# A change to a kernel

A Trainium2 kernel in raw Bass. Each change is traced through the code before it is run; then its result is given, and at the end why.

## The inputs

From the reference program:

~~~python
kernel_name = 'mk_macaron_d2_jaxref_r8_976b86'
~~~

The reference program's inputs, by name, type and shape:

~~~text
L0_attn_x: float32 [2, 1024, 128]
L0_attn_Wi: float32 [256, 128]
L0_attn_bi: float32 [128]
L0_attn_Wf: float32 [256, 128]
L0_attn_bf: float32 [128]
L0_attn_Wg: float32 [256, 128]
L0_attn_bg: float32 [128]
L0_attn_Wo: float32 [256, 128]
L0_attn_bo: float32 [128]
L0_attn_Weg: float32 [128, 128]
L0_attn_beg: float32 [128]
L0_attn_gamma: float32 [128]
L0_attn_beta: float32 [128]
L0_ffn_Wqkv: float32 [6, 128, 3072]
L0_ffn_q_scale: float32 [6, 64]
L0_ffn_k_scale: float32 [6, 64]
L0_ffn_Wo: float32 [6, 1024, 128]
L0_ffn_ln_g: float32 [6, 128]
L0_ffn_ln_b: float32 [6, 128]
L0_ffn_W1: float32 [6, 128, 682]
L0_ffn_b1: float32 [6, 682]
L0_ffn_W2: float32 [6, 341, 128]
L0_ffn_b2: float32 [6, 128]
L1_attn_weight_qkv: float32 [128, 384]
L1_attn_out_w: float32 [128, 128]
L1_attn_out_b: float32 [128]
L1_ffn_wg1: float32 [128, 32]
L1_ffn_bg1: float32 [32]
L1_ffn_wg2: float32 [32, 40]
L1_ffn_bg2: float32 [40]
L1_ffn_We: float32 [20, 128, 128]
L1_ffn_be: float32 [20, 128]
~~~

## The kernel

This version passes the check below. Parts that the changes do not touch are left out, as marked.

~~~python
from contextlib import ExitStack
import numpy as np
import concourse.bass as bass
from concourse import mybir
F32 = mybir.dt.float32
F16 = mybir.dt.float16
BF16 = mybir.dt.bfloat16
I32 = mybir.dt.int32
ALU = mybir.AluOpType
ACT = mybir.ActivationFunctionType
AX = mybir.AxisListType
P = 128
B, T = 2, 1024
NT = T // P
DEPTH, HEADS, DH, WIN = 6, 16, 64, 32
# ... lines 16 to 33 left out
def rope_tables():
# ... lines 35 to 41 left out
    scale = (base[None, :] ** power[:, None]).astype(np.float32)
    scale = np.concatenate([scale, scale], -1)
    sign = np.where(np.arange(DH) < DH // 2, -1, 1).astype(np.float32)
    cos, sin = np.cos(freqs), np.sin(freqs) * sign
    inv = (np.float32(1.0) / scale).astype(np.float32)
    four = np.stack([cos * scale * np.float32(QK_SCALE), sin * scale * np.float32(QK_SCALE), cos * inv, sin * inv])
# ... lines 48 to 54 left out
def rsqrt_steps(dve, done, at, v, y, t, least, add, between={}):
# ... lines 56 to 63 left out
    step(dve.tensor_scalar(v, v, add, least, ALU.add, ALU.max))
    step(dve.tensor_scalar(y.bitcast(I32), v.bitcast(I32), 1, None, ALU.logical_shift_right))
    step(dve.tensor_scalar(y.bitcast(I32), y.bitcast(I32), -1.0, RSQRT_SEED, ALU.mult, ALU.add))
    for _ in range(3):
        step(dve.tensor_tensor(t, y, y, ALU.mult))
        step(dve.scalar_tensor_tensor(out=t, in0=t, scalar=-0.5, in1=v, op0=ALU.mult, op1=ALU.mult))
        step(dve.scalar_tensor_tensor(out=y, in0=t, scalar=1.5, in1=y, op0=ALU.add, op1=ALU.mult))
# ... lines 71 to 75 left out
def start_at_one(nc, sems):
    with nc.Block() as block:
        @block.sync
        def _(sp):
            for sem in sems:
                sp.sem_inc(sem, 1)
# ... lines 82 to 84 left out
    def sb(name, shape, dt=F32):
        return ctx.enter_context(nc.sbuf_tensor(name, shape, dt))
# ... lines 87 to 89 left out
    def sem(name):
        if not held:
            ctx.callback(give_back)
        held.append(nc.alloc_semaphore(name=name))
        return held[-1]
# ... lines 95 to 100 left out
        sb, ps, sem = scope(nc, ctx)
# ... lines 102 to 179 left out
def norm_phase(nc, c, name, src, dst, affine=None):
    NGR = B * NG
    with ExitStack() as ctx:
        sb, ps, sem = scope(nc, ctx)
# ... lines 184 to 194 left out
        with nc.Block() as block:
# ... lines 196 to 207 left out
            def _(dve):
# ... lines 209 to 220 left out
                for g in range(NGR):
                    for j in range(4):
                        dve.tensor_scalar(xn[:, g, j, :], tok[g][:, j, :], mv[:, g, j, 0:1],
                                          rstd[:, g * 4 + j:g * 4 + j + 1], ALU.subtract, ALU.mult).then_inc(xn_ready, 1)
            @block.scalar
            def _(act):
                for g, (b, s) in enumerate(place):
                    act.wait_ge(back_ready, g + 1)
                    if affine:
                        gain, offset = (c.cols[:, c.col[x]:c.col[x] + 1] for x in affine)
                        act.activation(dst[:, b, s:s + GT], back[g][:, :], ACT.Identity, bias=offset, scale=gain).then_inc(out_done, 1)
                    else:
                        act.copy(dst[:, b, s:s + GT], back[g][:, :]).then_inc(out_done, 1)
def attention_phase(nc, c, layer, nm):
# ... lines 235 to 257 left out
    with nc.Block() as block:
        @block.gpsimd
        def _(pool):
# ... lines 261 to 267 left out
            def stages(project, turn, attend, finish):
# ... lines 269 to 276 left out
                if turn:
                    b, t, n, later = turn
                    for i in range(2):
                        pool.wait_ge(s.t_ready, 4 * n + 2 * i + 2)
                        part = slice(i * INNER, (i + 1) * INNER)
                        pool.tensor_tensor(t1[:, part], t1[:, part], t2[:, part], ALU.add).then_inc(s.rot_sum, 1)
                    pool.wait_ge(s.newton, NEWTON * (n + 1))
                    for i in range(2):
                        pool.wait_ge(s.rot_sum, 2 * n + i + 1)
                        part = slice(i * INNER, (i + 1) * INNER)
                        pool.tensor_tensor(qview(t1[:, part]), qview(t1[:, part]),
                                           c.rnorm[:, i * HEADS:(i + 1) * HEADS].unsqueeze(2).to_broadcast([P, HEADS, DH]),
                                           ALU.mult).then_inc(s.scaled, 1)
# ... lines 290 to 398 left out
        def _(dve):
            def cosine(i, t, n):
                part = slice(i * INNER, (i + 1) * INNER)
                dve.tensor_tensor(qview(t1[:, part]), qview(qk[:, part]),
                                  c.rl[:, 2 * i, bass.ds(t * DH, DH)].unsqueeze(1).to_broadcast([P, HEADS, DH]),
                                  ALU.mult).then_inc(s.t_ready, 1)
            def sine(i, t, n):
                part = slice(i * INNER, (i + 1) * INNER)
                table = c.rl[:, 2 * i + 1, bass.ds(t * DH, DH)].rearrange("p (a d) -> p a d", a=2)
                dve.tensor_tensor(t2[:, part].rearrange("p (h a d) -> p h a d", a=2, d=DH // 2), swapped(qk[:, part]),
                                  table.unsqueeze(1).to_broadcast([P, HEADS, 2, DH // 2]),
                                  ALU.mult).then_inc(s.t_ready, 1)
            def stages(project, turn, attend, finish):
                if attend:
# ... lines 413 to 418 left out
                    dve.tensor_tensor(pr[:, :, :].rearrange("p (k a) j -> p a k j", a=2),
                                      sc.rearrange("p (a k j) -> p a k j", a=2, j=KEYS),
                                      c.mx[:, :].rearrange("p (a k) -> p a k", a=2).unsqueeze(3).to_broadcast([P, 2, PAIRS, KEYS]),
                                      ALU.subtract).then_inc(s.centred, 1)
                if project:
                    n = project[2]
                    for i in range(2):
                        dve.wait_ge(s.sq_done, 2 * n + i + 1)
                        dve.tensor_reduce(c.ssq[:, i * HEADS:(i + 1) * HEADS], qview(sq[:, i * INNER:(i + 1) * INNER]),
                                          AX.X, ALU.add).then_inc(s.ssq_done, 1)
                if finish:
                    b, t, n, _ = finish
                    dve.wait_ge(s.wo_done, n + 1)
                    dve.tensor_tensor(c.xB[:, b, bass.ds(PAD + t * P, P)], vo[:, 0:P],
                                      c.xA[:, b, bass.ds(PAD + t * P, P)], ALU.add).then_inc(s.x_done, 1)
                def row_sums():
                    if attend:
                        n = attend[2]
                        dve.wait_ge(s.exp_done, n + 1)
                        dve.tensor_reduce(c.rsum[:, :], pr[:, :, :], AX.X, ALU.add).then_inc(s.inverted, 1)
# ... lines 439 to 454 left out
                if attend:
# ... lines 456 to 460 left out
                    dve.tensor_tensor(c.On[:, :, :].rearrange("p (k a) d -> p a k d", a=2),
                                      vo.rearrange("p (a k d) -> p a k d", a=2, d=DH),
                                      c.rsum[:, :].rearrange("p (k a) -> p a k", a=2).unsqueeze(3).to_broadcast([P, 2, PAIRS, DH]),
                                      ALU.mult).then_inc(s.o_normed, 1)
                if project:
                    sine(1, project[1], project[2])
            for i in range(2):
                scale = c.qks[:, i, bass.ds(layer * DH, DH)]
                dve.tensor_tensor(c.rl[:, 2 * i, :].rearrange("p (t d) -> p t d", d=DH), c.rope[:, 2 * i, :, :],
                                  scale.unsqueeze(1).to_broadcast([P, NT, DH]), ALU.mult).then_inc(s.table, 1)
                other = c.qks[:, 2 + i, bass.ds(layer * DH, DH)]
                dve.tensor_tensor(c.rl[:, 2 * i + 1, :].rearrange("p (t d) -> p t d", d=DH), c.rope[:, 2 * i + 1, :, :],
                                  other.unsqueeze(1).to_broadcast([P, NT, DH]), ALU.mult).then_inc(s.table, 1)
# ... lines 474 to 477 left out
        def _(act):
            def stages(project, turn, attend, finish):
# ... lines 480 to 485 left out
                if attend:
                    n = attend[2]
                    act.wait_ge(s.centred, n + 1)
                    act.activation(pr[:, :, :], pr[:, :, :], ACT.Exp).then_inc(s.exp_done, 1)
# ... lines 490 to 524 left out
            act.activation(c.scrap[:, :], c.ones[:, 0:1], ACT.Exp).then_inc(s.table_load, 1)
# ... lines 526 to 535 left out
class TransformerSemaphores:
    def __init__(self, sem, nm):
# ... lines 538 to 559 left out
        self.f_out, self.f_x, self.f_cols, self.f_next = (
            sem(nm + "_f_out"), sem(nm + "_f_x"), sem(nm + "_f_cols"), sem(nm + "_f_next"))
        self.f_load = sem(nm + "_f_load")
def ffn_phase(nc, c, layer, nm):
# ... lines 564 to 568 left out
    with nc.Block() as block:
        @block.tensor
        def _(pe):
# ... lines 572 to 580 left out
            def expand(g, i):
# ... lines 582 to 585 left out
                gate, lin = pairs[q % 2]
                pe.matmul(gate[0:w, :], c.W1[:, FF + at:FF + at + w], c.fxnT[:, g % 2, :], start=True, stop=True).then_inc(s.f_h, 1)
                pe.matmul(lin[0:w, :], c.W1[:, at:at + w], c.fxnT[:, g % 2, :], start=True, stop=True).then_inc(s.f_h, 1)
            def contract(g):
# ... lines 590 to 592 left out
                last.then_inc(s.f_out, 1)
# ... lines 594 to 605 left out
        def _(dve):
# ... lines 607 to 622 left out
            def normalise(g):
                if g >= 2:
                    dve.wait_ge(s.f_turned, group0 + g - 1)
                for j in range(4):
                    n = 4 * g + j
                    dve.tensor_scalar(c.fxn[:, g % 2, j, :], rows[g][:, j * P:(j + 1) * P], c.fmv[:, n, 0:1], c.frstd[:, n:n + 1],
                                      ALU.subtract, ALU.mult).then_inc(s.f_xn, 1)
            def multiply(g, i):
# ... lines 631 to 633 left out
                dve.scalar_tensor_tensor(out=c.fh[0:w, g % 2, i, :], in0=pairs[q % 2][1][0:w, :], scalar=c.lcols[0:w, 3 + i:4 + i],
                                         in1=c.fg[0:w, i, :], op0=ALU.add, op1=ALU.mult).then_inc(s.f_prod, 1)
            def finish(g):
                b, at = place[g]
                dve.wait_ge(s.f_out, group0 + g + 1)
                dve.scalar_tensor_tensor(out=c.xA[:, b, PAD + at:PAD + at + GT], in0=rows[g], scalar=c.lcols[:, 2:3],
                                         in1=c.xB[:, b, PAD + at:PAD + at + GT], op0=ALU.add, op1=ALU.add).then_inc(s.f_x, 1)
# ... lines 641 to 652 left out
        def _(act):
            act.activation(c.scrap[:, :], c.ones[:, 0:1], ACT.Gelu).then_inc(s.f_load, 1)
            act.wait_ge(s.f_cols, layer + 1)
            def scale(g):
                act.wait_ge(s.f_turned, group0 + g + 1)
                if g >= 2:
                    act.wait_ge(s.f_h, 2 * chunk0 + 2 * NC * (g - 1))
                act.activation(c.fxnT[:, g % 2, :], rows[g], ACT.Identity, bias=c.lcols[:, 1:2], scale=c.lcols[:, 0:1]).then_inc(s.f_xnT, 1)
            def gelu(g, i):
                w, q = FFC[i][1], NC * g + i
                act.wait_ge(s.f_h, 2 * chunk0 + 2 * q + 1)
                if g > 0:
                    act.wait_ge(s.f_prod, chunk0 + q - NC + 1)
                act.activation(c.fg[0:w, i, :], pairs[q % 2][0][0:w, :], ACT.Gelu, bias=c.lcols[0:w, 6 + i:7 + i]).then_inc(s.f_gelu, 1)
            scale(0)
            for g in range(NGR):
                gelu(g, 0)
                gelu(g, 1)
                if g + 1 < NGR:
                    scale(g + 1)
                gelu(g, 2)
        @block.sync
        def _(sp):
            nxt = sp.snap((layer + 1) % (TEST.get("depth", DEPTH)))
            sp.dma_start(c.Wqkv[:, :], c.d["L0_ffn_Wqkv"][bass.ds(nxt, 1)].rearrange("l p n -> p (l n)")).then_inc(s.f_next, 16)
            sp.dma_start(c.Wo[:, :, :], c.d["L0_ffn_Wo"][bass.ds(nxt, 1)].rearrange("l (j p) n -> p (l j) n", p=P)).then_inc(s.f_next, 16)
            sp.wait_ge(s.f_next, 32 * (layer + 1))
            settle(sp, c)
def residual_phase(nc, c, name, scale):
    with ExitStack() as ctx:
        _, _, sem = scope(nc, ctx)
        done = sem(name)
        with nc.Block() as block:
            @block.vector
            def _(dve):
                for b in range(B):
                    dve.scalar_tensor_tensor(out=c.X[:, b, PAD:PAD + T], in0=c.xA[:, b, PAD:PAD + T], scalar=scale, in1=c.X[:, b, PAD:PAD + T],
                                             op0=ALU.mult, op1=ALU.add).then_inc(done, 1)
def transformer(nc, c, nm, dump=None):
    norm_phase(nc, c, nm + "n", c.X, c.xA)
    with ExitStack() as ctx:
        sb, ps, sem = scope(nc, ctx)
        c.rl = sb("rl" + nm, [P, 4, NT * DH])
        with ExitStack() as low:
            sb, ps, _ = scope(nc, low)
            c.xq = [sb(f"xq{b}" + nm, [P, P]) for b in range(B)]
            c.xs = [sb(f"xs{b}" + nm, [P, WIN + P]) for b in range(B)]
            c.t1, c.t2, c.sq = (sb(x + nm, [P, 2 * INNER]) for x in ("t1", "t2", "sq"))
            c.ssq, c.rnorm, c.ntmp = (sb(x + nm, [P, 2 * HEADS]) for x in ("ssq", "rnorm", "ntmp"))
            c.mx, c.rsum = (sb(x + nm, [P, HEADS]) for x in ("mx", "rsum"))
            c.QT = sb("QT" + nm, [P, PAIRS, P])
            c.Vw = sb("Vw" + nm, [P, NW, PAIRS * DH])
            c.On = sb("On" + nm, [P, HEADS, DH])
            c.probs = sb("probs" + nm, [P, HEADS, KEYS])
            c.PT, c.OT = (sb(x + nm, [P, PAIRS * P]) for x in ("PT", "OT"))
            c.fxs, c.fxnT = sb("fxs" + nm, [P, B, T]), sb("fxnT" + nm, [P, 2, GT])
            c.fxn = sb("fxn" + nm, [P, 2, 4, P])
            c.fg, c.fh = sb("fg" + nm, [P, 3, GT]), sb("fh" + nm, [P, 2, 3, GT])
            c.fstat, c.fmv = sb("fstat" + nm, [P, B * NT, 6]), sb("fmv" + nm, [P, B * NT, 2])
            c.fvar, c.frstd, c.ftmp = (sb(x + nm, [P, B * NT]) for x in ("fvar", "frstd", "ftmp"))
            c.lcols = sb("lcols" + nm, [P, LV])
            bank = ps("banks" + nm, [P, 8 * 512])
            c.qk_ps, c.vo_ps, c.sc_ps = bank[:, 0:2048], bank[:, 2048:3072], bank[:, 3072:4096]
            part = lambda i: bank[:, i * 512:(i + 1) * 512]
            c.row_ps = [part(i) for i in range(4)]
            c.h_ps = [(part(4), part(5)), (part(6), part(7))]
            c.sems[nm] = TransformerSemaphores(sem, nm)
            with nc.Fori(0, c.depth) as layer:
                attention_phase(nc, c, layer, nm)
                ffn_phase(nc, c, layer, nm)
    residual_phase(nc, c, nm + "res", 0.5)
GATES = ("i", "f", "o", "g")
EARLY_TERMS = [(0, 0), (1, 0), (2, 0), (0, 1), (1, 1)]
LAST_TERM = (0, 2)
MOST = 1e37
def recurrence_phase(nc, c):
    with ExitStack() as ctx:
        sb, ps, sem = scope(nc, ctx)
        Wg = sb("Wgates", [P, 4, 2, P])
        Wparts = sb("Wparts", [P, 3, 3, P], BF16)
        wrest = sb("wrest", [P, 3, P])
        bias = sb("gate_bias", [1, 4, P])
        Weg = sb("Weg", [P, P])
        hbuf = [sb(f"hbuf{i}", [P, B, CH]) for i in range(2)]
# ... lines 737 to 743 stand in the diff
        o_bank = [ps(f"o_bank{i}", [P, 512]) for i in range(2)]
        e_bank = ps("e_bank", [P, 512])
        w_in, zeroed, w_split = sem("r_w_in"), sem("r_zeroed"), sem("r_w_split")
        table_loaded, g_done, s_done, o_done, e_done = (
# ... lines 748 to 755 stand in the diff
        with nc.Block() as block:
            @block.sync
            def _(sp):
                for i, g in enumerate(GATES):
                    sp.dma_start(Wg[:, i, :, :], c.d[f"L0_attn_W{g}"].rearrange("(a p) n -> p a n", p=P)).then_inc(w_in, 16)
                    sp.dma_start(bias[:, i, :], c.d[f"L0_attn_b{g}"].rearrange("(a n) -> a n", a=1)).then_inc(w_in, 16)
                sp.dma_start(Weg[:, :], c.d["L0_attn_Weg"]).then_inc(w_in, 16)
                sp.wait_ge(w_in, 16 * 9)
            @block.gpsimd
            def _(pool):
                pool.memset(cn[:, :, :], 0.0).then_inc(zeroed, 1)
                pool.memset(hbuf[1][:, :, :], 0.0).then_inc(zeroed, 1)
                pool.memset(hparts[:, :, :], 0.0).then_inc(zeroed, 1)
            @block.vector
            def _(dve):
                dve.wait_ge(w_in, 16 * 9)
                W = Wg[:, 0:3, 1, :]
                dve.tensor_copy(Wparts[:, :, 0, :], W).then_inc(w_split, 1)
                dve.wait_ge(w_split, 1)
                dve.tensor_tensor(wrest[:, :, :], W, Wparts[:, :, 0, :], ALU.subtract).then_inc(w_split, 1)
                dve.wait_ge(w_split, 2)
                dve.tensor_copy(Wparts[:, :, 1, :], wrest[:, :, :]).then_inc(w_split, 1)
                dve.wait_ge(w_split, 3)
                dve.tensor_tensor(Wparts[:, :, 2, :], wrest[:, :, :], Wparts[:, :, 1, :], ALU.subtract).then_inc(w_split, 1)
        with nc.Block() as block:
            @block.tensor
            def _(pe):
                def project(j, at, which):
                    gate, part = which // 2, which % 2
                    if GATES[gate] in "go":
                        bank = g_bank if GATES[gate] == "g" else o_bank
                        out = bank[j][:, 0:CH * B].rearrange("p (s b) -> p b s", b=B)
                        first = part == 0
                    else:
                        out = s_bank[j][:, 0:CH * 2 * B].rearrange("p (s g b) -> p g b s", g=2, b=B)[:, gate]
                        first = which == 0
                    if part == 0:
                        lhsT, rhs = bias[0:1, gate, :], c.ones[0:1, 0:B * CH].rearrange("p (b s) -> p b s", b=B)
                    else:
                        lhsT, rhs = Wg[:, gate, 0, :], c.xA[:, :, bass.ds(at, CH)]
                    return pe.matmul(out, lhsT, rhs, start=first, stop=False, skip_group_check=True)
                def recur(out, gate, terms):
                    for w_part, h_part in terms:
                        last = pe.matmul(out, Wparts[:, gate, w_part, :], hparts[:, h_part, :], start=False,
                                         stop=(w_part, h_part) == LAST_TERM, skip_group_check=True)
                    return last
                for which in range(8):
                    project(0, PAD, which)
                with pe.Fori(0, CHUNKS // 2) as it:
                    for j in range(2):
                        for s in range(CH):
                            n = it * (2 * CH) + j * CH + s
                            h = hbuf[j][:, :, s - 1] if s else hbuf[1 - j][:, :, CH - 1]
                            i_out, f_out = (s_bank[j][:, (s * 2 + gate) * B:(s * 2 + gate + 1) * B] for gate in range(2))
                            o_out = o_bank[j][:, s * B:(s + 1) * B]
                            pe.wait_ge(h_ready, n + 1)
# ... lines 812 to 823 stand in the diff
                                project(1 - j, it * (2 * CH) + (PAD + (j + 1) * CH), s // 2)
            @block.scalar
            def _(act):
                act.activation(c.scrap[:, :], c.ones[:, 0:1], ACT.Exp).then_inc(table_loaded, 1)
                with act.Fori(0, CHUNKS // 2) as it:
                    for j in range(2):
                        for s in range(CH):
# ... lines 831 to 841 stand in the diff
            @block.vector
            def _(dve):
                with dve.Fori(0, CHUNKS // 2) as it:
                    for j in range(2):
                        for s in range(CH):
# ... lines 847 to 864 stand in the diff
                            dve.wait_ge(fno_done, n + 1)
# ... lines 866 to 871 stand in the diff
                            dve.reciprocal(rn[:, :], no[:, :]).then_inc(rn_done, 1)
                            dve.wait_ge(c_done, n + 1)
                            dve.wait_ge(rn_done, n + 1)
                            h = hbuf[j][:, :, s]
                            dve.tensor_tensor(h, cn[:, 0, :], rn[:, :], ALU.mult).then_inc(h_ready, 1)
                            dve.tensor_tensor(hparts[:, 0, :], cn[:, 0, :], rn[:, :], ALU.mult).then_inc(h_split, 1)
                            dve.wait_ge(h_ready, n + 1 + 1)
# ... lines 879 to 889 stand in the diff
                with pool.Fori(0, CHUNKS // 2) as it:
                    for j in range(2):
                        pool.wait_ge(h_ready, it * (2 * CH) + (j + 1) * CH + 1)
                        at = it * (2 * CH) + (PAD + j * CH)
                        pool.tensor_tensor(c.xB[:, :, bass.ds(at, CH)], hbuf[j][:, :, :], c.xA[:, :, bass.ds(at, CH)],
                                           ALU.add).then_inc(y_done, 1)
def experts_phase(nc, c, nm):
    E, N16 = EXPERTS, B * NT
    EP = E + 8 - TOPK
    with ExitStack() as ctx:
        sb, ps, sem = scope(nc, ctx)
        wg1, wg2, bg1 = sb("wg1" + nm, [P, GH]), sb("wg2" + nm, [GH, 2 * E]), sb("bg1" + nm, [GH, 1])
        bg2, We, be = sb("bg2" + nm, [P, 2 * E]), sb("We" + nm, [P, E, P]), sb("be" + nm, [E, P])
        hT = sb("hT" + nm, [GH, B, T])
        lg, pb, gates = sb("lg" + nm, [P, N16, E]), sb("pb" + nm, [P, N16, EP]), sb("gates" + nm, [P, N16, EP])
        mx, sm = sb("emx" + nm, [P, N16]), sb("esm" + nm, [P, N16])
        top, drop = sb("top" + nm, [P, N16, 8]), sb("drop" + nm, [P, N16, 8])
        gT = sb("gT" + nm, [E, B, T])
        xt = [sb(f"ext{b}" + nm, [P, P]) for b in range(B)]
        y = [[sb(f"ey{b}{i}" + nm, [P, P]) for i in range(2)] for b in range(B)]
        with ExitStack() as low:
            _, ps, sem = scope(nc, low)
            h_ps = [ps(f"eh{i}" + nm, [P, 512]) for i in range(4)]
            l_ps = ps("el" + nm, [P, 512])
            w_in, small_in, h_done, gelu, logits = (sem(nm + x) for x in ("w_in", "small_in", "h_done", "gelu", "logits"))
            soft, exped, topped = (sem(nm + x) for x in ("soft", "exped", "topped"))
            gt_turned, gt_ready, filled, loaded = sem(nm + "gt_turned"), sem(nm + "gt_ready"), sem(nm + "filled"), sem(nm + "loaded")
            with nc.Block() as block:
                @block.sync
                def _(sp):
                    with nc.allow_non_contiguous_dma(reason="a short vector to a column"):
                        sp.dma_start(bg1[:, :], c.d["L1_ffn_bg1"].rearrange("(p a) -> p a", a=1)).then_inc(small_in, 16)
                    sp.dma_start(wg1[:, :], c.d["L1_ffn_wg1"]).then_inc(small_in, 16)
                    sp.dma_start(wg2[:, :], c.d["L1_ffn_wg2"]).then_inc(small_in, 16)
                    sp.dma_start(bg2[:, :], c.d["L1_ffn_bg2"].partition_broadcast(P)).then_inc(small_in, 16)
                    sp.dma_start(be[:, :], c.d["L1_ffn_be"]).then_inc(small_in, 16)
                    sp.dma_start(We[:, :, :], c.d["L1_ffn_We"].rearrange("e p n -> p e n")).then_inc(w_in, 16)
                    sp.wait_ge(w_in, 16)
                    sp.wait_ge(small_in, 16 * 5)
                @block.gpsimd
                def _(pool):
                    pool.memset(pb[:, :, E:EP], -1.0).then_inc(filled, 1)
                    pool.memset(drop[:, :, TOPK:8], -1.0).then_inc(filled, 1)
                @block.tensor
                def _(pe):
                    pe.wait_ge(small_in, 16 * 5)
                    for g in range(4):
                        pe.matmul(h_ps[g][0:GH, :], wg1[:, :], c.xA[:, g // 2, PAD + (g % 2) * GT:PAD + (g % 2 + 1) * GT],
                                  start=True, stop=True).then_inc(h_done, 1)
                    for n in range(N16):
                        if n % 4 == 0:
                            pe.wait_ge(gelu, n // 4 + 1)
                        last = pe.matmul(l_ps[:, n * E:(n + 1) * E], hT[:, n // NT, (n % NT) * P:(n % NT + 1) * P], wg2[:, 0:E],
                                         start=True, stop=True)
                    last.then_inc(logits, 1)
                    for g in range(4):
                        pe.wait_ge(topped, N16 + 1)
                        for j in range(4):
                            last = pe.transpose(h_ps[g][0:E, j * P:(j + 1) * P], gates[:, 4 * g + j, 0:E], c.ident[:, :])
                        last.then_inc(gt_turned, 1)
                @block.scalar
                def _(act):
                    for g in range(4):
                        act.wait_ge(h_done, g + 1)
                        act.activation(hT[:, g // 2, (g % 2) * GT:(g % 2 + 1) * GT], h_ps[g][0:GH, :], ACT.Gelu, bias=bg1[:, :]).then_inc(gelu, 1)
                    act.wait_ge(soft, 3)
                    act.activation(pb[:, :, 0:E], lg[:, :, :], ACT.Exp).then_inc(exped, 1)
                    for g in range(4):
                        act.wait_ge(gt_turned, g + 1)
                        act.copy(gT[:, g // 2, (g % 2) * GT:(g % 2 + 1) * GT], h_ps[g][0:E, :]).then_inc(gt_ready, 1)
                @block.vector
                def _(dve):
                    k = 0
                    def step(instruction):
                        nonlocal k
                        k += 1
                        instruction.then_inc(soft, 1)
                        dve.wait_ge(soft, k)
                    def wide(a, w=E):
                        return a.unsqueeze(2).to_broadcast([P, N16, w])
                    dve.wait_ge(logits, 1)
                    dve.wait_ge(filled, 2)
                    step(dve.tensor_tensor(lg[:, :, :], l_ps[:, 0:N16 * E].rearrange("p (n e) -> p n e", e=E),
                                           bg2[:, 0:E].unsqueeze(1).to_broadcast([P, N16, E]), ALU.add))
                    step(dve.tensor_reduce(mx[:, :], lg[:, :, :], AX.X, ALU.max))
                    step(dve.tensor_tensor(lg[:, :, :], lg[:, :, :], wide(mx[:, :]), ALU.subtract))
                    dve.wait_ge(exped, 1)
                    step(dve.tensor_reduce(sm[:, :], pb[:, :, 0:E], AX.X, ALU.add))
                    step(dve.reciprocal(sm[:, :], sm[:, :]))
                    step(dve.tensor_tensor(pb[:, :, 0:E], pb[:, :, 0:E], wide(sm[:, :]), ALU.mult))
# ... lines 980 to 987 left out
                    dve.tensor_tensor(gates[:, :, 0:E], pb[:, :, 0:E], gates[:, :, 0:E], ALU.subtract).then_inc(topped, 1)
        with ExitStack() as low:
            _, ps, sem = scope(nc, low)
            z_ps, o_ps = ps("ez" + nm, [P, E * P]), ps("eo" + nm, [P, 512])
            x_taken, z_done, y_done, turned, added = (sem(nm + x) for x in ("x_taken", "z_done", "y_done", "turned", "added"))
            start_at_one(nc, [added, y_done])
            with nc.Block() as block:
# ... lines 995 to 1006 left out
                def _(pe):
                    def body(b, t, n):
                        pe.wait_ge(x_taken, n + 1)
                        for i in range(5):
                            pe.wait_ge(y_done, n * E + 0 + 1)
                            pe.matmul(z_ps[:, i * 512:(i + 1) * 512], xt[b][:, :],
                                      We[:, 4 * i:4 * i + 4, :].rearrange("p e n -> p (e n)"), start=True, stop=True).then_inc(z_done, 1)
                        pe.wait_ge(y_done, (n + 1) * E + 1)
# ... lines 1015 to 1019 left out
                def _(dve):
                    def body(b, t, n):
                        for e in range(E):
                            if e % 4 == 0:
                                dve.wait_ge(z_done, 5 * n + e // 4 + 1)
                            gate = c.gates_now[:, e:e + 1]
# ... lines 1026 to 1030 left out
                            if e < 2:
                                dve.tensor_scalar(acc, z, gate, None, ALU.mult).then_inc(y_done, 1)
                            else:
                                dve.wait_ge(y_done, n * E + e - 1 + 1)
                                dve.scalar_tensor_tensor(out=acc, in0=z, scalar=gate, in1=acc, op0=ALU.mult, op1=ALU.add).then_inc(y_done, 1)
                        dve.wait_ge(turned, n + 1)
                        at = PAD + t * P
                        dve.scalar_tensor_tensor(out=c.X[:, b, bass.ds(at, P)], in0=o_ps[:, 0:P], scalar=0.5,
                                                 in1=c.X[:, b, bass.ds(at, P)], op0=ALU.mult, op1=ALU.add).then_inc(added, 1)
                    c.gates_now = ctx.enter_context(nc.sbuf_tensor("gates_now" + nm, [P, E], F32))
                    c.gates_sem = sem(nm + "gates_taken")
                    tiles(dve, body)
def full_attention_phase(nc, c):
    BAND = P // 4
    with ExitStack() as ctx:
        sb, ps, sem = scope(nc, ctx)
# ... lines 1047 to 1058 left out
        with nc.Block() as block:
# ... lines 1060 to 1092 left out
            def _(act):
                for what in range(2):
                    for g in range(4):
                        act.wait_ge(made, 4 * what + g + 1)
                        act.activation((qT, kT)[what][:, g // 2, (g % 2) * GT:(g % 2 + 1) * GT], part(4 * what + g), ACT.Copy,
                                       scale=(float(P) ** -0.5, 1.0)[what]).then_inc(evacuated, 1)
# ... lines 1099 to 1105 left out
        y_done, y_ready, o_done, added = sem("fa_y_done"), sem("fa_y_ready"), sem("fa_o_done"), sem("fa_added")
        start_at_one(nc, [scored, exped, pt_ready, y_ready, added, p_turned, y_done])
        s_ps, t_ps, y_ps, o_ps = [part(0, 2), part(2, 2)], part(4, 2), part(6), part(7)
        with nc.Block() as block:
# ... lines 1110 to 1122 left out
            def _(pe):
# ... lines 1124 to 1130 left out
                def rest(b, t, n):
# ... lines 1132 to 1140 left out
                    last.then_inc(y_done, 1)
                    pe.wait_ge(y_ready, n + 1 + 1)
                    pe.wait_ge(added, n + 1)
                    pe.matmul(o_ps[:, 0:P], owT[:, :], yT[b][:, :], start=True, stop=True).then_inc(o_done, 1)
# ... lines 1145 to 1150 left out
            def _(dve):
                with dve.Fori(0, NT) as t:
                    for b in range(B):
# ... lines 1154 to 1157 left out
                        dve.tensor_scalar(mx[b][:, :], mx[b][:, :], -1.0, None, ALU.mult).then_inc(negated, 1)
                    for b in range(B):
# ... lines 1160 to 1163 left out
                        dve.tensor_scalar(pr[b][:, :], pr[b][:, :], sm[b][:, 0:1], None, ALU.mult).then_inc(normed, 1)
                    for b in range(B):
                        n = t * B + b
                        dve.wait_ge(o_done, n + 1)
                        at = PAD + t * P
                        bias = c.cols[:, c.col["L1_attn_out_b"]:c.col["L1_attn_out_b"] + 1]
                        dve.scalar_tensor_tensor(out=c.X[:, b, bass.ds(at, P)], in0=o_ps[:, 0:P], scalar=bias,
                                                 in1=c.X[:, b, bass.ds(at, P)], op0=ALU.add, op1=ALU.add).then_inc(added, 1)
            @block.scalar
            def _(act):
                act.activation(c.scrap[:, :], c.ones[:, 0:1], ACT.Exp).then_inc(turned_w, 1)
                with act.Fori(0, NT) as t:
                    for b in range(B):
# ... lines 1177 to 1179 left out
                        act.activation(pr[b][:, :], s_ps[b], ACT.Exp, bias=mx[b][:, 0:1], accum_out=sm[b][:, 0:1]).then_inc(exped, 1)
                    for b in range(B):
                        n = t * B + b
                        act.wait_ge(p_turned, n + 1 + 1)
                        act.wait_ge(y_done, t * B + 1)
                        act.copy(pT[b][:, :], t_ps).then_inc(pt_ready, 1)
                        act.wait_ge(y_done, n + 1 + 1)
# ... lines 1187 to 1189 left out
        sb, ps, sem = scope(nc, ctx)
# ... lines 1191 to 1218 left out
        sb, ps, sem = scope(nc, ctx)
# ... lines 1220 to 1272 left out
~~~

## The check

Each version is built for the chip and then run in the instruction-level simulator with its race detector on. The run must end, and the outputs must be finite and agree with the reference within bounds. A version can fail by a data race, a semaphore race, a deadlock, NaN or inf, wrong values, a read of memory that it has not written, or a refusal by the build. The simulator fills memory that was never written with NaN and refuses most reads of bytes that still belong to an earlier tile. The race detector takes semaphore waits and drains, with what follows from them, as order. Queue order serves between TensorE's matmuls and transposes, except in the row-tile case below; on another engine it does not order a compute instruction's write after an earlier compute instruction's read, whatever the distance. It also counts as data races, when nothing orders them, two engines on one PSUM bank and 32-partition quadrant, reads included; two matmuls from different row tiles of one tiling mode into one bank and quadrant; and two Pool instructions in which different Q7 cores both read or both write the same 16 partitions, the cores being counted from each operand's start partition. A wait on an engine's compute instruction covers its earlier compute instructions. Most reads of SBUF or PSUM bytes last written under another tensor's name are refused, padding included.

## Change 1, to the kernel above

~~~diff
--- before.py
+++ after.py
@@ -737,7 +737,7 @@
         hparts, hrest = sb("hparts", [P, 3, B], BF16), sb("hrest", [P, B])
         tg, es, sg, ex, eo = sb("tg", [P, B]), sb("es", [P, 2, B]), sb("sg", [P, 2, B]), sb("ex", [P, B]), sb("eo", [P, B])
         cn, fcn = sb("cn", [P, 2, B]), sb("fcn", [P, 2, B])
-        so, iso, fno = sb("so", [P, B]), sb("iso", [P, B]), sb("fno", [P, B])
+        so, nso, iso, fno = sb("so", [P, B]), sb("nso", [P, B]), sb("iso", [P, B]), sb("fno", [P, B])
         ig, no, rn = sb("ig", [P, B]), sb("no", [P, B]), sb("rn", [P, B])
         g_bank = [ps(f"g_bank{i}", [P, 512]) for i in range(2)]
         s_bank = [ps(f"s_bank{i}", [P, 512]) for i in range(2)]
@@ -748,8 +748,8 @@
             sem("r_table_loaded"), sem("r_g_done"), sem("r_s_done"), sem("r_o_done"), sem("r_e_done"))
         tg_ready, es_ready, ex_ready, eo_ready, h_ready = (
             sem("r_tg_ready"), sem("r_es_ready"), sem("r_ex_ready"), sem("r_eo_ready"), sem("r_h_ready"))
-        h_split, sg_done, so_done, iso_done, fno_done, fcn_done, ig_done, c_done, n_done, no_done, rn_done, y_done = (
-            sem("r_" + x) for x in ("h_split", "sg_done", "so_done", "iso_done", "fno_done", "fcn_done", "ig_done", "c_done",
+        h_split, sg_done, so_done, nso_done, iso_done, fno_done, fcn_done, ig_done, c_done, n_done, no_done, rn_done, y_done = (
+            sem("r_" + x) for x in ("h_split", "sg_done", "so_done", "nso_done", "iso_done", "fno_done", "fcn_done", "ig_done", "c_done",
                                     "n_done", "no_done", "rn_done", "y_done"))
         CHUNKS = T // CH
         start_at_one(nc, [h_ready, y_done] + 4 * [h_split])
@@ -812,12 +812,12 @@
                             pe.matmul(g_bank[j][:, s * B:(s + 1) * B], Wg[:, 3, 1, :], h, start=False, stop=True,
                                       skip_group_check=True).then_inc(g_done, 1)
                             pe.wait_ge(h_split, 4 * n + 2)
-                            recur(i_out, 0, EARLY_TERMS)
-                            recur(f_out, 1, EARLY_TERMS)
+                            for gate, out in ((2, o_out), (0, i_out), (1, f_out)):
+                                recur(out, gate, EARLY_TERMS)
                             pe.wait_ge(h_split, 4 * n + 4)
+                            recur(o_out, 2, [LAST_TERM]).then_inc(o_done, 1)
                             recur(i_out, 0, [LAST_TERM])
                             recur(f_out, 1, [LAST_TERM]).then_inc(s_done, 1)
-                            recur(o_out, 2, EARLY_TERMS + [LAST_TERM]).then_inc(o_done, 1)
                             pe.wait_ge(tg_ready, n + 1)
                             pe.matmul(e_bank[:, 0:B], Weg[:, :], tg[:, :], start=True, stop=True).then_inc(e_done, 1)
                             if s % 2 == 1:
@@ -831,11 +831,11 @@
                             n = it * (2 * CH) + j * CH + s
                             act.wait_ge(g_done, n + 1)
                             act.activation(tg[:, :], g_bank[j][:, s * B:(s + 1) * B], ACT.Tanh).then_inc(tg_ready, 1)
+                            act.wait_ge(o_done, n + 1)
+                            act.activation(eo[:, :], o_bank[j][:, s * B:(s + 1) * B], ACT.Exp, scale=-1.0).then_inc(eo_ready, 1)
                             act.wait_ge(s_done, n + 1)
                             act.activation(es[:, :, :].rearrange("p g b -> p (g b)"), s_bank[j][:, s * 2 * B:(s + 1) * 2 * B],
                                            ACT.Exp, scale=-1.0).then_inc(es_ready, 1)
-                            act.wait_ge(o_done, n + 1)
-                            act.activation(eo[:, :], o_bank[j][:, s * B:(s + 1) * B], ACT.Exp, scale=-1.0).then_inc(eo_ready, 1)
                             act.wait_ge(e_done, n + 1)
                             act.activation(ex[:, :], e_bank[:, 0:B], ACT.Exp,
                                            bias=c.cols[:, c.col["L0_attn_beg"]:c.col["L0_attn_beg"] + 1]).then_inc(ex_ready, 1)
@@ -847,18 +847,19 @@
                             n = it * (2 * CH) + j * CH + s
                             if s == CH // 2:
                                 dve.wait_ge(y_done, it * 2 + j + 1)
+                            dve.wait_ge(eo_ready, n + 1)
+                            dve.tensor_scalar(so[:, :], eo[:, :], MOST, 1.0, ALU.min, ALU.add).then_inc(so_done, 1)
                             dve.wait_ge(es_ready, n + 1)
                             dve.tensor_scalar(sg[:, :, :], es[:, :, :], 1.0, None, ALU.add).then_inc(sg_done, 1)
-                            dve.wait_ge(eo_ready, n + 1)
-                            dve.tensor_scalar(so[:, :], eo[:, :], MOST, 1.0, ALU.min, ALU.add).then_inc(so_done, 1)
+                            dve.wait_ge(so_done, n + 1)
+                            dve.tensor_tensor(nso[:, :], cn[:, 1, :], so[:, :], ALU.mult).then_inc(nso_done, 1)
                             dve.wait_ge(sg_done, 2 * n + 1)
                             dve.reciprocal(sg[:, :, :], sg[:, :, :]).then_inc(sg_done, 1)
                             dve.wait_ge(sg_done, 2 * n + 2)
+                            dve.tensor_tensor(iso[:, :], sg[:, 0, :], so[:, :], ALU.mult).then_inc(iso_done, 1)
+                            dve.wait_ge(nso_done, n + 1)
+                            dve.tensor_tensor(fno[:, :], nso[:, :], sg[:, 1, :], ALU.mult).then_inc(fno_done, 1)
                             dve.tensor_tensor(fcn[:, :, :], cn[:, :, :], sg[:, 1:2, :].to_broadcast([P, 2, B]), ALU.mult).then_inc(fcn_done, 1)
-                            dve.wait_ge(so_done, n + 1)
-                            dve.tensor_tensor(iso[:, :], sg[:, 0, :], so[:, :], ALU.mult).then_inc(iso_done, 1)
-                            dve.wait_ge(fcn_done, n + 1)
-                            dve.tensor_tensor(fno[:, :], fcn[:, 1, :], so[:, :], ALU.mult).then_inc(fno_done, 1)
                             dve.tensor_tensor(ig[:, :], sg[:, 0, :], tg[:, :], ALU.mult).then_inc(ig_done, 1)
                             dve.wait_ge(ex_ready, n + 1)
                             dve.wait_ge(iso_done, n + 1)
@@ -866,6 +867,7 @@
                             for b in range(B):
                                 dve.scalar_tensor_tensor(out=no[:, b:b + 1], in0=ex[:, b:b + 1], scalar=iso[:, b:b + 1],
                                                          in1=fno[:, b:b + 1], op0=ALU.mult, op1=ALU.add).then_inc(no_done, 1)
+                            dve.wait_ge(fcn_done, n + 1)
                             dve.wait_ge(ig_done, n + 1)
                             dve.tensor_tensor(cn[:, 0, :], ig[:, :], fcn[:, 0, :], ALU.add).then_inc(c_done, 1)
                             dve.wait_ge(no_done, 2 * n + 2)
@@ -879,11 +881,11 @@
                             dve.wait_ge(h_split, 4 * n + 4 + 1)
                             dve.tensor_tensor(hparts[:, 1, :], h, hparts[:, 0, :], ALU.subtract).then_inc(h_split, 1)
                             dve.tensor_tensor(hrest[:, :], h, hparts[:, 0, :], ALU.subtract).then_inc(h_split, 1)
+                            dve.wait_ge(h_split, 4 * n + 4 + 3)
+                            dve.tensor_tensor(hparts[:, 2, :], hrest[:, :], hparts[:, 1, :], ALU.subtract).then_inc(h_split, 1)
                             for b in range(B):
                                 dve.scalar_tensor_tensor(out=cn[:, 1, b:b + 1], in0=ex[:, b:b + 1], scalar=sg[:, 0, b:b + 1],
                                                          in1=fcn[:, 1, b:b + 1], op0=ALU.mult, op1=ALU.add).then_inc(n_done, 1)
-                            dve.wait_ge(h_split, 4 * n + 4 + 3)
-                            dve.tensor_tensor(hparts[:, 2, :], hrest[:, :], hparts[:, 1, :], ALU.subtract).then_inc(h_split, 1)
                             dve.wait_ge(n_done, 2 * n + 2)
             @block.gpsimd
             def _(pool):
~~~

### Trace

1. The hunks, in order.
   - Hunk 1 adds the SBUF tile `nso` [P, B], 8 bytes per partition, beside `so`, `iso`, `fno`.
   - Hunk 2 adds the semaphore `nso_done` at the same position in both lists.
   - Hunk 3 (TensorE) moves the early terms of `o_out` ahead of `i_out` and `f_out`, and puts the last `o` term with `o_done` before the last `i` and `f` terms with `s_done`. It touches `o_bank[j]` and `s_bank[j]`.
   - Hunk 4 (ScalarE) puts the `eo` Exp before the `es` Exp.
   - Hunk 5 (VectorE) computes `so` first, then `nso = cn[1]*so`, then `fno = nso*sg[1]`, with `fcn` after it.
   - Hunk 6 adds `dve.wait_ge(fcn_done, n + 1)` before the write of `cn[:, 0, :]`.
   - Hunk 7 moves the write of `hparts[:, 2, :]` (`h_split`) ahead of the two writes of `cn[:, 1, b:b + 1]` (`n_done`).

2. Names. The target list and the string tuple each run h_split, sg_done, so_done, nso_done, iso_done and so on, so every semaphore gets its own name. `nso` is first written by the new multiply and then read by `fno` after `dve.wait_ge(nso_done, n + 1)`. Growth is 8 bytes per partition, so no space sum is needed.

3. TensorE terms. Does an early term read an unwritten part? `EARLY_TERMS` uses h parts 0 and 1. `start_at_one` gives `h_split` four counts, and each step adds four: part 0, part 1, `hrest`, part 2.
   - At n=0 the waits are 2 and 4, met by the initial counts, with `hparts` zeroed by the pool.
   - At n=1 the waits are 6 and 8. Count 6 is part 1 of step 0 and count 8 is its part 2.
   - At n=1023 they are 4094 and 4096.

   The last term (0, 2) comes after 4n+4, as it must.

4. Overwriting `hparts` while TensorE reads it. The final recurrent matmul is now `recur(f_out, 1, [LAST_TERM]).then_inc(s_done, 1)`. ScalarE waits `s_done` n+1 before `es`, and VectorE waits `es_ready` n+1 before it reaches `hparts[:, 0, :]`. The wait covers the earlier `o` and `i` matmuls, so this closes.

5. PSUM banks. Can ScalarE read `o_bank[j]` while TensorE writes it? After `o_done` TensorE writes `s_bank[j]`, `e_bank` and, through `project(1 - j, ...)`, the other buffer's banks. The next write to `o_bank[j]` follows `h_split` 4(n+1)+2, which VectorE gives only after its `eo_ready` n+1 wait. At a chunk switch the first projection comes at s=1, behind `h_ready` n+1, which covers VectorE's step at s=0 and the ScalarE reads it waited for. The Trainium skill's PSUM page demands separation by bank and quadrant, and these semaphores give it. Two groups open at once in `s_bank[j]` use disjoint columns with start=False.

6. Could the new wait order deadlock? TensorE gives g_done, o_done, s_done, waits `tg_ready`, then gives e_done. ScalarE consumes g, o, s, e in that order and gives `tg_ready` right after g. VectorE takes eo, es, ex in the order ScalarE writes them. No cycle appears.

7. VectorE's first half. `ig` reads `tg`. The wait on `eo_ready` n+1 covers ScalarE's earlier Tanh, so that read is ordered. `nso` reads `cn[:, 1, :]`, whose writers in step n-1 are covered by `dve.wait_ge(n_done, 2 * n + 2)` at that step's end. The overwrites of `so`, `nso`, `iso` and `fno` follow waits on their readers' results (`nso_done`, `iso_done`, `fno_done`, `no_done`). `fcn` is overwritten after `c_done` and `n_done`.

8. `cn[:, 0, :]`. Its writer reads `fcn[:, 0, :]` and overwrites what `fcn` read. Previously the `fcn_done` wait stood before `fno`. The inserted `dve.wait_ge(fcn_done, n + 1)` takes its place, and the later `cn[:, 1, ...]` write is behind the same wait.

9. Hunk 7. The moved `n` updates read `ex`, `sg`, `fcn`. For `sg` and `fcn` the next writer is VectorE itself, behind the `n_done` wait. `ex` is written by ScalarE: `act.activation(ex[:, :], e_bank[:, 0:B], ACT.Exp, ...)`. What orders that write in step n+1 after the VectorE reads `in0=ex[:, b:b + 1]` of step n?
   - ScalarE waits in step n+1 only for `g_done`, `o_done`, `s_done` and `e_done`, at n+2. All four come from TensorE.
   - TensorE waits there for `h_ready` n+2, `h_split` 4n+6 and 4n+8, and `tg_ready` n+2.
   - The last VectorE event in that chain is count 4n+8 of `h_split`, from the write of `hparts[:, 2, :]`.

   Before the change, the two `n` updates stood ahead of that write on VectorE, so the wait for 4n+8 covered them. Now they stand behind it, and a wait covers only earlier instructions.

10. With numbers, step 0 to step 1. VectorE issues `hparts[:, 2, :]`, raising `h_split` to 8, then the two reads of `ex`, raising `n_done` to 1 and 2. TensorE passes `h_split` 8, issues the last o, i and f terms and the `e_bank` matmul, and gives `e_done` 2. ScalarE then overwrites `ex`. `n_done` is waited on by VectorE alone. No increment that VectorE makes after that wait feeds TensorE or ScalarE before the `ex` write of step 1: `so_done`, `nso_done`, `sg_done`, `iso_done`, `fno_done`, `fcn_done` and `ig_done` stay on VectorE, and `tg_ready` comes from ScalarE. `y_done` is waited on only by VectorE among the printed waits. The hunks print the whole ScalarE loop body, so no further wait hides there.

11. Does elapsed time rescue it? The `ex` write is several instructions away and would probably land late enough for right values. The check takes semaphore waits and drains as order, and the Trainium skill's architecture page says the engines are independent, synchronised only through semaphores. The pair stays unordered for n = 0 through 1022.

12. Weighing. Steps 2 to 8 close. The one fault is the write of `ex` on ScalarE against the previous step's reads of `ex` on VectorE, unordered on every schedule from step 1 onward. Values would likely stay right, so the race detector is expected to stop the run first, with a data race on `ex`.

Verdict before the run: it fails with a data race (chance of passing: 4 in 100).

### Result

The version failed with a data race.

~~~text
RaceCondition: Single-core race (core 0)
WRITE(ex) without proper synchronization with prior op READ(ex) which is DVE instruction #2946, but this WRITE is only synchronized with DVE instructions through #2945.
Prior Instruction I-5539 : DVE TensorScalarPtr out=[dt.float32@cn_set+2:[[4, 128], [1, 1]]] in=[dt.float32@ex_set:[[2, 128], [1, 1]], dt.float32@sg_set:[[4, 128], [1, 1]], dt.float32@fcn_set+2:[[4, 128], [1, 1]]] op0=AluOpType.mult reverse0=False op1=AluOpType.add reverse1=False apply_transpose=False is_tensor_scalar_addr=False is_scalar_tensor_tensor=True is_tensor_tensor_scan=False negate_second_output=False  update:S[r_n_done]++1
Current Instruction I-5177 : ACT Activation wait:S[r_e_done]>=R[Activation_tmp_5168] out=[dt.float32@ex_set:[[2, 128], [1, 2]]] in=[dt.float32@e_bank_set:[[512, 128], [1, 2]], dt.float32@cols_set+58:[[128, 128], [1, 1]], 1, 0] func=ActivationFunctionType.Exp  update:S[r_ex_ready]++1
~~~

## Trying a fix

Step 9 found it: DVE #2946 is the `cn[:, 1, 0:1]` update reading `ex`; ACT's `ex` write is ordered only through #2945, the moved `hparts[:, 2, :]` write. ScalarE must wait for `n_done`; starting that semaphore at one avoids a zero wait and keeps the new order.

~~~diff
--- before.py
+++ after.py
@@ -753,5 +753,5 @@
                                     "n_done", "no_done", "rn_done", "y_done"))
         CHUNKS = T // CH
-        start_at_one(nc, [h_ready, y_done] + 4 * [h_split])
+        start_at_one(nc, [h_ready, y_done, n_done] + 4 * [h_split])
         with nc.Block() as block:
             @block.sync
@@ -837,4 +837,5 @@
                             act.activation(es[:, :, :].rearrange("p g b -> p (g b)"), s_bank[j][:, s * 2 * B:(s + 1) * 2 * B],
                                            ACT.Exp, scale=-1.0).then_inc(es_ready, 1)
+                            act.wait_ge(n_done, 2 * n + 1)
                             act.wait_ge(e_done, n + 1)
                             act.activation(ex[:, :], e_bank[:, 0:B], ACT.Exp,
@@ -887,5 +888,5 @@
                                 dve.scalar_tensor_tensor(out=cn[:, 1, b:b + 1], in0=ex[:, b:b + 1], scalar=sg[:, 0, b:b + 1],
                                                          in1=fcn[:, 1, b:b + 1], op0=ALU.mult, op1=ALU.add).then_inc(n_done, 1)
-                            dve.wait_ge(n_done, 2 * n + 2)
+                            dve.wait_ge(n_done, 2 * n + 2 + 1)
             @block.gpsimd
             def _(pool):
~~~

Before step n, `n_done` holds 1 + 2n once both updates of step n-1 are done, so ScalarE's wait for 2n + 1 covers both reads of `ex`. At n=0 the initial count meets it. VectorE's own wait rises to 2n + 3. No cycle forms: those updates need only `ex_ready` n from the step before. The later increments follow `ex_ready` n+1, hence the wait. The main risk is a second, hidden race; rechecking `es`, `eo`, `tg`, `sg` and the banks shows none. Chance of passing: 92 in 100.

The patched version passed the check.

The run confirms that the wait closes the pair; the patched version was not run on a chip. It cures the fault, giving up only overlap of the `ex` write with the previous updates. "ScalarE must wait" is too strong: TensorE could wait before the `e_bank` matmul. "need only `ex_ready` n" is also false: those updates also stand behind `es_ready`, `eo_ready` and VectorE's own waits.

## Why change 1 failed

By the check's rule, a wait on a compute instruction covers it and its earlier compute instructions, so the `h_split` count that TensorE waits for orders nothing that VectorE issues after it. In the passing kernel the two updates stood before the write that raises that count, and were covered.

The Trainium skill calls unsynchronised access from independent engines a real hazard. A chip lacks this order too; whether values would go wrong there is not run.

The trace in hindsight. Step 9 decided it, following `e_done` back to `h_split` 4n+8. Step 10's numbers recount correctly, and in the failing version VectorE alone waits on `n_done`; in the patched version ScalarE does so too.

The results confirm the unordered pair and that ordering it is enough for the check. Step 11's remark that the write would "probably land late enough" rests on timing and is not run.

To carry over. When an instruction whose increment other engines wait on is moved ahead of other accesses on the same engine, trace every buffer that those read to its next writer on another engine, and every buffer that they write to its next reader or writer there; in PSUM, trace also every bank and 32-partition quadrant that they touch to its next access there, reads included. Check that the waits of that next access still reach, directly or through other engines, a compute instruction or a drain at or after the ones left behind.
